# A change to a kernel

A Trainium2 kernel in raw Bass. Each change is traced through the code before it is run; then its result is given, and at the end why.

## The inputs

The reference program's inputs, by name, type and shape:

~~~text
x: float32 [2048, 256]
adj: int32 [2048, 2048]
L0_gnn_in_W: float32 [256, 256]
L0_gnn_in_b: float32 [256]
L0_gnn_out_W: float32 [256, 256]
L0_gnn_out_b: float32 [256]
L0_gnn_r_W: float32 [256, 768]
L0_gnn_r_b: float32 [256]
L0_gnn_z_W: float32 [256, 768]
L0_gnn_z_b: float32 [256]
L0_gnn_h_W: float32 [256, 768]
L0_gnn_h_b: float32 [256]
L0_gnn_o1_W: float32 [256, 256]
L0_gnn_o1_b: float32 [256]
L0_gnn_o2_W: float32 [256, 256]
L0_gnn_o2_b: float32 [256]
L1_gnn_w_self: float32 [256, 256]
L1_gnn_w_neigh: float32 [256, 256]
~~~

## The kernel

This version passes the check below. Parts that the changes do not touch are left out, as marked.

~~~python
from contextlib import ExitStack
import concourse.bass as bass
from concourse import mybir
ALU = mybir.AluOpType
ACT = mybir.ActivationFunctionType
AX = mybir.AxisListType
F32 = mybir.dt.float32
F16 = mybir.dt.float16
I32 = mybir.dt.int32
P = 128
N = 2048
D = 256
STEPS = 5
TILES = N // P
CHUNK = 512
CHUNKS = N // CHUNK
PER_CHUNK = CHUNK // P
FT = D // P
KT = 3 * FT
UNITS = 3 * FT
R, Z, H = 0, 1, 2
HI, LO = 0, 1
EPS = 1e-5
STATE_SCALE = 2.0 ** 11
TH_SCALE = 2.0 ** 15
EXP_MASK = 0x7F800000
MANT = 2.0 ** 23
RSQRT_GUESS = 0x5F3759DF
def gnn_kernel(nc, x, adj, in_W, in_b, out_W, out_b, r_W, r_b, z_W, z_b, h_W, h_b,
               o1_W, o1_b, o2_W, o2_b, w_self, w_neigh, out):
    ctx = ExitStack()
    with ctx:
        ctx.enter_context(nc.allow_non_contiguous_dma(reason="biases as columns, 256 numbers each"))
        def sb(name, shape, dt):
            return ctx.enter_context(nc.sbuf_tensor(name, shape, dt))
        def sem(name):
            return ctx.enter_context(nc.semaphore(name))
# ... lines 38 to 45 left out
        ident = sb("ident", [P, P], F32)
# ... lines 47 to 74 left out
        DB = D + 1
# ... lines 76 to 82 left out
        head_n = late[:, 12288:14336].rearrange("p (w g d) -> p w g d", w=4, g=FT)
# ... lines 84 to 86 left out
        wsum_all = late[:, 16128:16384]
# ... lines 88 to 97 left out
        psum = ctx.enter_context(nc.psum_tensor("psum", [P, 8, CHUNK], F32))
        bank = [psum[:, i, :] for i in range(8)]
# ... lines 100 to 141 left out
        state_new = sem("state_new")
# ... lines 143 to 148 left out
        ones_ready = sem("ones_ready")
# ... lines 150 to 152 left out
        head_scaled = sem("head_scaled")
        head_turned = sem("head_turned")
# ... lines 155 to 160 left out
        th_split = sem("th_split")
        norm_ready = sem("norm_ready")
        h2t_hi = sem("h2t_hi")
        h2t_split = sem("h2t_split")
        wsum_summed = sem("wsum_summed")
        wsum_ready = sem("wsum_ready")
        th_summed = sem("th_summed")
        th_ready = sem("th_ready")
        o2_summed = sem("o2_summed")
        o2_taken = sem("o2_taken")
        h2_ready = sem("h2_ready")
        h2_turned = sem("h2_turned")
# ... lines 173 to 179 left out
        N_WEIGHT_DMAS = 3 + 2 + 2
        DEG_SPLIT = 1152
        def chunk_of(c):
            return slice(c * CHUNK, (c + 1) * CHUNK)
        def adj_moving(g, jt, c):
            if g < FT:
                return AT16[:, PER_CHUNK * c:PER_CHUNK * (c + 1), jt, :]
            return A16[:, jt, chunk_of(c)]
        def uv_slot(c, g):
            return c % 2 if g == 0 else g + 1
        GROUPS = [(Z, 0, 4), (Z, 1, 5), (R, 0, 6), (R, 1, 7), (H, 0, 4), (H, 1, 5)]
        G = len(GROUPS)
        UV = 2 * FT
        TH_BANKS = [(0, 1), (2, 3)]
        OUT_BANKS = [6, 7, 4, 5]
        H2_BANKS = [(0, 1), (2, 4), (5, 0), (1, 2)]
        TURNS = [(0, 1), (2, 3), (0, 1), (6, 7)]
        DEG_BANKS = [6, 7, 6, 7, 4, 5, 6, 7]
        X_SLOT = [0, 0, 1, 1]
        X_BANKS = [0, 6, 2, 0]
        TURN_AT, COMBINE_AT, SCALE_AT, BACK_AT, LOW_AT = 1, 2, 3, 4, 5
        def unit_at(slot, stage):
            return [slot - stage] if 0 <= slot - stage < UNITS else []
        DEG_SLOTS = {9: 0, 10: 1, 13: 2}
        PRODUCTS = {s: [(2, range(s - 1, s))] for s in range(4, TILES)}
        PRODUCTS[3] = [(2, range(0, 3))]
        for s, piece in enumerate([(0, range(0, 4)), (0, range(4, 8)), (0, range(8, 12)), (0, range(12, TILES)),
                                   (3, range(0, 8)), (1, range(0, 4)), (1, range(4, 8))], 7):
            PRODUCTS[s].append(piece)
        CAST_IN = {s: [s + 1] for s in range(5)}
        CAST_IN[5] = [6, 7]
        CAST_IN.update({s: [s + 2] for s in range(6, TILES - 2)})
        PRODUCTS_LEFT = [(1, range(8, TILES)), (2, [TILES - 1]), (3, range(8, TILES))]
        block = ctx.enter_context(nc.Block())
        @block.sync
        def _(sp):
            for c in range(CHUNKS):
                sp.dma_start(xs[:, 4 * c:4 * c + 4, :],
                             x[chunk_of(c), :].rearrange("(t p) d -> p t d", p=P)).then_inc(x_loaded[c], 16)
            def load_gate_weights():
                for q, src in enumerate((r_W, z_W, h_W)):
                    sp.dma_start(wst[:, 2 * q:2 * q + 2, :],
                                 src.rearrange("(m p) k -> p m k", p=P)).then_inc(weights_loaded, 16)
                for s, (src, b) in enumerate(((in_W, in_b), (out_W, out_b))):
                    sp.dma_start(inw[:, s, :, 0:D],
                                 src.rearrange("(k p) d -> p k d", p=P)).then_inc(weights_loaded, 16)
                    sp.dma_start(inw[:, s, :, D:DB],
                                 b.rearrange("(k p a) -> p k a", p=P, a=1)).then_inc(weights_loaded, 16)
            for it in range(TILES):
                if it >= 2:
                    sp.wait_ge(adj_cast, it - 1)
                sp.dma_start(a_in[:, it % 2, :], adj[it * P:(it + 1) * P, :]).then_inc(adj_loaded[it % 2], 16)
                if it == 0:
                    load_gate_weights()
                if it == 3:
                    for q, src in enumerate((r_b, z_b, h_b)):
                        sp.dma_start(gate_b[:, 2 * q:2 * q + 2],
                                     src.rearrange("(m p) -> p m", p=P)).then_inc(biases_loaded, 16)
                    sp.dma_start(o1b[:, :], o1_b.rearrange("(m p) -> p m", p=P)).then_inc(biases_loaded, 16)
            sp.wait_ge(uv_summed, STEPS * CHUNKS * UV)
            for w, src in enumerate((o1_W, o2_W, w_self, w_neigh)):
                sp.dma_start(head_n[:, w, :, :], src.rearrange("(g p) d -> p g d", p=P)).then_inc(head_loaded, 16)
            sp.dma_start(o2b_all, o2_b.rearrange("(a d) -> a d", a=1).broadcast_to([P, D])).then_inc(head_loaded, 16)
            for c in range(CHUNKS):
                sp.dma_start(xr[:, 4 * c:4 * c + 4, :],
                             x[chunk_of(c), :].rearrange("(t p) d -> p t d", p=P)).then_inc(xr_loaded, 16)
            for b in range(2 * CHUNKS):
                sp.wait_ge(out_ready, b + 1)
                sp.dma_start(out[2 * b * P:(2 * b + 2) * P, :].rearrange("(t p) d -> p t d", p=P),
                             x1[:, 2 * b:2 * b + 2, :]).then_inc(stored, 16)
            sp.wait_ge(stored, 16 * 2 * CHUNKS)
        @block.gpsimd
        def _(pool):
            nc.gpsimd.memset(ident[:, :], 0.0).then_inc(ident_zeroed, 1)
            nc.gpsimd.memset(ones16[:, :], 1.0)
            pool.wait_ge(ident_zeroed, 1)
            nc.gpsimd.affine_select(out=ident[:, :], in_=ident[:, :], compare_op=ALU.not_equal, fill=1.0,
                                    base=0, pattern=[[-1, P]], channel_multiplier=1).then_inc(ident_ready, 1)
            pool.wait_ge(ident_ready, 1)
            nc.gpsimd.tensor_copy(ident16[:, :], ident[:, :]).then_inc(ident16_ready, 1)
            left = slice(0, DEG_SPLIT)
            nc.gpsimd.memset(deg_out[:, left], 0.0).then_inc(deg_added, 1)
            for it in range(TILES):
                for c in range(CHUNKS):
                    if X_SLOT[c] == it:
                        pool.wait_ge(h0_ready, c + 1)
                        rows = slice(4 * c, 4 * c + 4)
                        nc.gpsimd.tensor_scalar(state_n[:, HI, rows, :], xs[:, rows, :], STATE_SCALE, None,
                                                ALU.mult).then_inc(h0_hi, 1)
                pool.wait_ge(adj_cast, it + 1)
                pool.wait_ge(deg_added, it + 1)
                nc.gpsimd.tensor_tensor(deg_out[:, left], deg_out[:, left], A16[:, it, left],
                                        ALU.add).then_inc(deg_added, 1)
            pool.wait_ge(uv_summed, STEPS * CHUNKS * UV)
            pool.wait_ge(uv_used, STEPS * CHUNKS - 1)
            nc.gpsimd.memset(ones32, 1.0).then_inc(ones_ready, 1)
            pool.wait_ge(head_loaded, 16 * 5)
            pool.wait_ge(xr_loaded, 16 * CHUNKS)
            for t in range(TILES):
                nc.gpsimd.tensor_tensor(xr[:, t, :], xr[:, t, :], o2b_all, ALU.add).then_inc(xb_ready, 1)
        @block.scalar
        def _(act):
            def cast(it):
                act.wait_ge(adj_loaded[it % 2], 16 * (it // 2 + 1))
                if it == TILES - 4:
                    act.wait_ge(x_turned, CHUNKS)
                    act.wait_ge(node_split, 2 * CHUNKS)
                nc.scalar.activation(A16[:, it, :], a_in[:, it % 2, :], ACT.Copy,
                                     accum_out=deg_col[:, it:it + 1]).then_inc(adj_cast, 1)
            cast(0)
            for it in range(TILES):
                for c in range(CHUNKS):
                    if X_SLOT[c] == it:
                        b = X_BANKS[c]
                        act.wait_ge(x_turned, c + 1)
                        nc.scalar.activation(state_t[:, :, chunk_of(c)], psum[:, b:b + 2, :],
                                             ACT.Copy).then_inc(state_new, FT)
                for ahead in CAST_IN.get(it, ()):
                    cast(ahead)
                for u in unit_at(it, TURN_AT):
# ... lines 300 to 302 left out
                    nc.scalar.activation(wt[:, u % 2, :, :], bank[0].rearrange("p (k n) -> p k n", k=4),
                                         ACT.Copy).then_inc(wt_ready, 1)
                for u in unit_at(it, COMBINE_AT):
                    act.wait_ge(w_combined, u + 1)
                    nc.scalar.activation(wst[:, u, 0:2 * D].rearrange("p (i d) -> p i d", i=2), psum[:, 6:8, 0:D],
                                         ACT.Copy)
                    nc.scalar.activation(c_gate[:, u, :], psum[:, 6:8, D], ACT.Copy).then_inc(cw_ready, 1)
                for u in unit_at(it, BACK_AT):
                    q, m = divmod(u, FT)
# ... lines 312 to 315 left out
                    nc.scalar.activation(W16[:, HI, q, 4:6, cols],
                                         bank[3][:, 0:2 * P].rearrange("p (k n) -> p k n", n=P),
                                         ACT.Copy).then_inc(w_hi, 1)
                if it in DEG_SLOTS:
                    c = DEG_SLOTS[it]
                    act.wait_ge(deg_maxed, c + 1)
                    nc.scalar.activation(deg_in[:, chunk_of(c)], bank[DEG_BANKS[c]],
                                         ACT.Copy).then_inc(deg_ready, 1)
            for i in range(CHUNKS - 1, 2 * CHUNKS):
                act.wait_ge(deg_maxed, i + 1)
                dst = deg_in[:, chunk_of(i)] if i < CHUNKS else deg_out[:, chunk_of(i - CHUNKS)]
                nc.scalar.activation(dst, bank[DEG_BANKS[i]], ACT.Copy).then_inc(deg_ready, 1)
            def split_state(t, c):
                for f in range(FT):
                    act.wait_ge(state_new, t * (CHUNKS * FT) + FT * c + f + 1)
                    nc.scalar.activation(ss[:, HI, f, :], state_t[:, f, chunk_of(c)], ACT.Copy,
                                         scale=k_scale[:, 0:1]).then_inc(s_hi, 1)
            def split_uv(t, c, g):
                act.wait_ge(uv_summed, t * (CHUNKS * UV) + UV * c + g + 1)
                user = c - 1 if g == 0 else c
                if user >= 1:
                    act.wait_ge(uv_used, t * CHUNKS + user)
                nc.scalar.activation(uv[:, uv_slot(c, g), HI, :], bank[g], ACT.Copy,
                                     scale=u_scale[:, 0:1]).then_inc(uv_hi, 1)
            def split_nodes(t, c):
                for j, b in enumerate(TURNS[c]):
                    act.wait_ge(turned, t * (2 * CHUNKS) + 2 * c + j + 1)
                    nc.scalar.activation(state_n[:, HI, 4 * c + 2 * j:4 * c + 2 * j + 2, :],
                                         bank[b].rearrange("p (t d) -> p t d", d=D), ACT.Copy,
                                         scale=STATE_SCALE).then_inc(node_hi, 1)
            def switch_on(t, c, n):
                q, m, b = GROUPS[n]
                u = FT * q + m
                act.wait_ge(gate_biased, t * (CHUNKS * G) + G * c + n + 1)
                dst = zt[:, m, :] if q == Z else bank[b]
                nc.scalar.activation(dst, bank[b], ACT.Tanh if q == H else ACT.Sigmoid,
                                     bias=gate_b[:, u:u + 1], scale=inv[:, u:u + 1]).then_inc(gate_on, 1)
            def split_rs(t, c):
                act.wait_ge(gate_summed, t * (CHUNKS * G) + G * c + 4)
                for f in range(FT):
                    act.wait_ge(rs_ready, t * (CHUNKS * FT) + FT * c + f + 1)
                    nc.scalar.activation(ss[:, HI, f, :], bank[6 + f], ACT.Copy,
                                         scale=k_scale[:, 0:1]).then_inc(rs_hi, 1)
            def split_final(c):
                act.wait_ge(state_new, STEPS * CHUNKS * FT + FT * (c + 1))
                nc.scalar.activation(fin[:, c, HI, :, :], state_t[:, :, chunk_of(c)], ACT.Copy,
                                     scale=STATE_SCALE).then_inc(final_hi, 1)
            def turned_heads():
                act.wait_ge(head_scaled, 1)
                for w in range(3):
                    act.wait_ge(head_turned, w + 1)
                    nc.scalar.activation(head_t[:, HI, w, :, :], bank[w].rearrange("p (k d) -> p k d", k=FT),
                                         ACT.Copy, scale=head_scale[:, w:w + 1]).then_inc(head_hi, 1)
                act.wait_ge(head_turned, 4)
                act.wait_ge(uv_used, STEPS * CHUNKS)
                nc.scalar.activation(neigh_t, bank[3].rearrange("p (k d) -> p k d", k=FT),
                                     ACT.Copy).then_inc(neigh_ready, 1)
            def hidden_on(c):
                for g, b in enumerate(TH_BANKS[c % 2]):
                    act.wait_ge(th_summed, FT * c + g + 1)
                    nc.scalar.activation(bank[b], bank[b], ACT.Tanh, bias=o1b[:, g:g + 1],
                                         scale=head_inv[:, 0:1]).then_inc(th_ready, 1)
                for g, b in enumerate(TH_BANKS[c % 2]):
                    act.wait_ge(th_ready, FT * c + g + 1)
                    nc.scalar.activation(th[:, HI, g, chunk_of(c)], bank[b], ACT.Copy,
                                         scale=TH_SCALE).then_inc(th_hi, 1)
            def step(t, final):
                for c in range(CHUNKS):
                    last = c == CHUNKS - 1
                    if not last:
                        split_uv(t, c + 1, 0)
                    for n in range(4):
                        switch_on(t, c, n)
                        if last and n < 3:
                            split_final(n) if final else split_nodes(t, n)
                    split_rs(t, c)
                    if not last:
                        split_uv(t, c + 1, 1)
                    elif final:
                        turned_heads()
                        hidden_on(0)
                    switch_on(t, c, 4)
                    switch_on(t, c, 5)
                    if not last:
                        split_state(t, c + 1)
                        split_uv(t, c + 1, 2)
                        split_uv(t, c + 1, 3)
                if not final:
                    split_state(t + 1, 0)
                    split_nodes(t, CHUNKS - 1)
                    for g in range(UV):
                        split_uv(t + 1, 0, g)
            act.wait_ge(u_scale_ready, 1)
            for g in range(UV):
                split_uv(0, 0, g)
            act.wait_ge(scales_ready, 1)
            act.wait_ge(biases_loaded, 16 * 4)
            split_state(0, 0)
            with act.Fori(0, STEPS - 1) as t:
                step(t, False)
            step(STEPS - 1, True)
            split_final(CHUNKS - 1)
            for c in range(1, CHUNKS):
                hidden_on(c)
            act.wait_ge(wsum_summed, 1)
            nc.scalar.activation(wsum_all, bank[3][:, 0:D], ACT.Copy).then_inc(wsum_ready, 1)
            def normalise(c):
                act.wait_ge(norm_ready, c // 2 + 1)
                for j in range(4 * c, 4 * c + 4):
                    ins = nc.scalar.activation(h2[:, j, :], x1[:, j, :], ACT.Relu, bias=shift[:, j:j + 1],
                                               scale=rstd[:, j:j + 1])
                ins.then_inc(h2_ready, 1)
            def turned_h2(c):
                for f, b in enumerate(H2_BANKS[c]):
                    act.wait_ge(h2_turned, FT * c + f + 1)
                    nc.scalar.activation(h2t[:, HI, f, chunk_of(c)], bank[b], ACT.Copy,
                                         scale=STATE_SCALE).then_inc(h2t_hi, 1)
            def park(c):
                act.wait_ge(h2col_ready, c + 1)
                for b in range(2 * c, 2 * c + 2):
                    act.wait_ge(self_summed, b + 1)
                    nc.scalar.activation(h2[:, 2 * b:2 * b + 2, :],
                                         bank[OUT_BANKS[b % 4]].rearrange("p (t d) -> p t d", d=D),
                                         ACT.Copy, scale=head_inv[:, 2:3]).then_inc(self_parked, 1)
            normalise(0)
            normalise(1)
            turned_h2(0)
            turned_h2(1)
            normalise(2)
            normalise(3)
            park(0)
            turned_h2(2)
            turned_h2(3)
            for c in range(1, CHUNKS):
                park(c)
        @block.vector
        def _(dve):
            chain = [0]
            def link(ins):
                chain[0] += 1
                ins.then_inc(dve_chain, 1)
                dve.wait_ge(dve_chain, chain[0])
            def inverse_root(sl):
# ... lines 459 to 469 left out
            def power_of_two(dst, src, exponent):
                link(nc.vector.tensor_scalar(dst.bitcast(I32), src.bitcast(I32), EXP_MASK, None, ALU.bitwise_and))
                link(nc.vector.tensor_scalar(dst.bitcast(I32), dst.bitcast(I32), -1.0, (exponent + 254) * MANT,
                                             ALU.mult, ALU.add))
# ... lines 474 to 555 left out
            def split_final(c):
                dve.wait_ge(final_hi, c + 1)
                nc.vector.scalar_tensor_tensor(fin[:, c, LO, :, :], state_t[:, :, chunk_of(c)], STATE_SCALE,
                                               fin[:, c, HI, :, :], ALU.mult, ALU.subtract).then_inc(final_split, 1)
            def max_heads():
                dve.wait_ge(head_loaded, 16 * 5)
                nc.vector.tensor_reduce(head_max, head_n[:, 0:3, :, :].rearrange("p w g d -> p w (g d)"), AX.X,
                                        ALU.max, apply_absolute_value=True).then_inc(head_maxed, 1)
            def scale_heads():
                dve.wait_ge(head_max_summed, 1)
                link(nc.vector.tensor_scalar(head_max, bank[3][:, 0:3], 2.0 ** -100, None, ALU.max))
                power_of_two(head_scale, head_max, 14)
                link(nc.vector.reciprocal(head_inv, head_scale))
                nc.vector.tensor_scalar(head_inv[:, 1:2], head_inv[:, 1:2], 1.0 / TH_SCALE, None, ALU.mult)
                nc.vector.tensor_scalar(head_inv[:, 2:3], head_inv[:, 2:3], 1.0 / STATE_SCALE, None, ALU.mult)
                nc.vector.tensor_scalar(head_inv[:, 0:1], head_inv[:, 0:1], 1.0 / STATE_SCALE, None,
                                        ALU.mult).then_inc(head_scaled, 1)
            def split_heads():
                for w in range(3):
                    dve.wait_ge(head_hi, w + 1)
                    nc.vector.scalar_tensor_tensor(head_t[:, LO, w, :, :], bank[w].rearrange("p (k d) -> p k d", k=FT),
                                                   head_scale[:, w:w + 1], head_t[:, HI, w, :, :],
                                                   ALU.mult, ALU.subtract).then_inc(head_split, 1)
            def split_hidden(c):
                for g, b in enumerate(TH_BANKS[c % 2]):
                    dve.wait_ge(th_hi, FT * c + g + 1)
                    nc.vector.scalar_tensor_tensor(th[:, LO, g, chunk_of(c)], bank[b], TH_SCALE,
                                                   th[:, HI, g, chunk_of(c)],
                                                   ALU.mult, ALU.subtract).then_inc(th_split, 1)
            LINKS = CHUNKS * (G + 2 * FT)
            links = [0]
            def step_link(t, ins):
                links[0] += 1
                ins.then_inc(step_chain, 1)
                dve.wait_ge(step_chain, t * LINKS + links[0])
            def split_state(t, c):
                for f in range(FT):
                    dve.wait_ge(s_hi, t * (CHUNKS * FT) + FT * c + f + 1)
                    nc.vector.scalar_tensor_tensor(ss[:, LO, f, :], state_t[:, f, chunk_of(c)],
                                                   k_scale[:, 0:1], ss[:, HI, f, :],
                                                   ALU.mult, ALU.subtract).then_inc(s_split, 1)
            def split_uv(t, c, g):
                dve.wait_ge(uv_hi, t * (CHUNKS * UV) + UV * c + g + 1)
                slot = uv_slot(c, g)
                nc.vector.scalar_tensor_tensor(uv[:, slot, LO, :], bank[g], u_scale[:, 0:1],
                                               uv[:, slot, HI, :], ALU.mult, ALU.subtract).then_inc(uv_split, 1)
            def split_nodes(t, c):
                for j, b in enumerate(TURNS[c]):
                    dve.wait_ge(node_hi, t * (2 * CHUNKS) + 2 * c + j + 1)
                    rows = slice(4 * c + 2 * j, 4 * c + 2 * j + 2)
                    nc.vector.scalar_tensor_tensor(state_n[:, LO, rows, :],
                                                   bank[b].rearrange("p (t d) -> p t d", d=D),
                                                   STATE_SCALE, state_n[:, HI, rows, :],
                                                   ALU.mult, ALU.subtract).then_inc(node_split, 1)
            def add_degrees(t, c, n):
                q, m, b = GROUPS[n]
                u = FT * q + m
                dve.wait_ge(gate_summed, t * (CHUNKS * G) + G * c + n + 1)
                step_link(t, nc.vector.scalar_tensor_tensor(bank[b], deg_in[:, chunk_of(c)],
                                                            c_gate[:, u, 0:1], bank[b], ALU.mult, ALU.add))
                nc.vector.scalar_tensor_tensor(bank[b], deg_out[:, chunk_of(c)], c_gate[:, u, 1:2],
                                               bank[b], ALU.mult, ALU.add).then_inc(gate_biased, 1)
            def reset_state(t, c, f):
                dve.wait_ge(gate_on, t * (CHUNKS * G) + G * c + 2 + f + 1)
                nc.vector.tensor_tensor(bank[6 + f], bank[6 + f], state_t[:, f, chunk_of(c)],
                                        ALU.mult).then_inc(rs_ready, 1)
            def split_rs(t, c):
                for f in range(FT):
                    dve.wait_ge(rs_hi, t * (CHUNKS * FT) + FT * c + f + 1)
                    nc.vector.scalar_tensor_tensor(ss[:, LO, f, :], bank[6 + f], k_scale[:, 0:1],
                                                   ss[:, HI, f, :], ALU.mult, ALU.subtract).then_inc(rs_split, 1)
            def update(t, c, f):
                dve.wait_ge(gate_on, t * (CHUNKS * G) + G * c + 4 + f + 1)
                h = bank[4 + f]
                st = state_t[:, f, chunk_of(c)]
                step_link(t, nc.vector.tensor_tensor(h, h, st, ALU.subtract))
                step_link(t, nc.vector.tensor_tensor(h, h, zt[:, f, :], ALU.mult))
                nc.vector.tensor_tensor(st, h, st, ALU.add).then_inc(state_new, 1)
            def step(t, final):
                links[0] = 0
                for c in range(CHUNKS):
                    last = c == CHUNKS - 1
                    if not last:
                        split_uv(t, c + 1, 0)
                    for n in range(4):
                        add_degrees(t, c, n)
                        if n >= 2:
                            reset_state(t, c, n - 2)
                        if last and n < 3:
                            split_final(n) if final else split_nodes(t, n)
                        if last and n == 2 and final:
                            max_heads()
                    split_rs(t, c)
                    if not last:
                        split_uv(t, c + 1, 1)
                    elif final:
                        scale_heads()
                        split_heads()
                        split_hidden(0)
                    add_degrees(t, c, 4)
                    add_degrees(t, c, 5)
                    update(t, c, 0)
                    update(t, c, 1)
                    if not last:
                        split_state(t, c + 1)
                        split_uv(t, c + 1, 2)
                        split_uv(t, c + 1, 3)
                if not final:
                    split_state(t + 1, 0)
                    split_nodes(t, CHUNKS - 1)
                    for g in range(UV):
                        split_uv(t + 1, 0, g)
# ... lines 668 to 670 left out
            split_state(0, 0)
            with dve.Fori(0, STEPS - 1) as t:
                step(t, False)
            step(STEPS - 1, True)
            def first_layer(c):
                for j in range(2):
                    b = 2 * c + j
                    dve.wait_ge(xb_ready, 2 * b + 2)
                    dve.wait_ge(o2_summed, b + 1)
                    rows = slice(2 * b, 2 * b + 2)
                    ins = nc.vector.scalar_tensor_tensor(x1[:, rows, :],
                                                         bank[OUT_BANKS[b % 4]].rearrange("p (t d) -> p t d", d=D),
                                                         head_inv[:, 1:2], xr[:, rows, :], ALU.mult, ALU.add)
                    ins.then_inc(o2_taken, 1)
                dve.wait_ge(o2_taken, 2 * c + 2)
                for j in range(4):
                    ins = nc.vector.bn_stats(stats[:, j, :], x1[:, 4 * c + j, :])
                link(ins)
                for j in range(4):
                    ins = nc.vector.bn_aggr(mv[:, 4 * c + j, :], stats[:, j, :])
                link(ins)
            def norms(pair):
                sl = slice(8 * pair, 8 * pair + 8)
                inverse_root(sl)
                nc.vector.scalar_tensor_tensor(shift[:, sl], mv[:, sl, 0], -1.0, rstd[:, sl],
                                               ALU.mult, ALU.mult).then_inc(norm_ready, 1)
            def split_column(c):
                sl = slice(4 * c, 4 * c + 4)
                dve.wait_ge(h2_ready, c + 1)
                link(nc.vector.tensor_scalar(h2col[:, sl, 0], h2[:, sl, 0], STATE_SCALE, None, ALU.mult))
                nc.vector.scalar_tensor_tensor(h2col[:, sl, 1], h2[:, sl, 0], STATE_SCALE, h2col[:, sl, 0],
                                               ALU.mult, ALU.subtract).then_inc(h2col_ready, 1)
            def split_h2(c):
                for f, b in enumerate(H2_BANKS[c]):
                    dve.wait_ge(h2t_hi, FT * c + f + 1)
                    nc.vector.scalar_tensor_tensor(h2t[:, LO, f, chunk_of(c)], bank[b], STATE_SCALE,
                                                   h2t[:, HI, f, chunk_of(c)],
                                                   ALU.mult, ALU.subtract).then_inc(h2t_split, 1)
            split_final(CHUNKS - 1)
            split_hidden(1)
            first_layer(0)
            split_hidden(2)
            first_layer(1)
            split_hidden(3)
            norms(0)
            split_column(0)
            split_column(1)
            first_layer(2)
            first_layer(3)
            norms(1)
            split_h2(0)
            split_h2(1)
            split_column(2)
            split_column(3)
            split_h2(2)
            split_h2(3)
            dve.wait_ge(s_summed, 1)
            link(nc.vector.tensor_reduce(s_col[:, :], bank[3][:, 0:2 * TILES].rearrange("p (t s) -> p t s", s=2),
                                         AX.X, ALU.add))
            link(nc.vector.tensor_scalar(deg_col[:, :], deg_col[:, :], 0.0, 1.0 / STATE_SCALE, ALU.is_gt, ALU.mult))
            link(nc.vector.tensor_tensor(s_col[:, :], s_col[:, :], deg_col[:, :], ALU.mult))
            dve.wait_ge(wsum_ready, 1)
            flat = "p t d -> p (t d)"
            for b in range(2 * CHUNKS):
                dve.wait_ge(self_parked, b + 1)
                for n in (2 * b, 2 * b + 1):
                    ins = nc.vector.scalar_tensor_tensor(h2[:, n, :], wsum_all, s_col[:, n:n + 1], h2[:, n, :],
                                                         ALU.mult, ALU.add)
                link(ins)
                rows = slice(2 * b, 2 * b + 2)
                nc.vector.scalar_tensor_tensor(x1[:, rows, :].rearrange(flat), h2[:, rows, :].rearrange(flat), 0.0,
                                               x1[:, rows, :].rearrange(flat), ALU.max, ALU.add).then_inc(out_ready, 1)
        @block.tensor
        def _(pe):
            mm = nc.tensor.matmul
            def sum_group(c, g, tiles):
                f = g % FT
# ... lines 748 to 754 left out
            for it in range(TILES):
# ... lines 756 to 764 left out
                for c in range(CHUNKS):
                    if X_SLOT[c] == it:
                        pe.wait_ge(h0_ready, c + 1)
                        if c == 3:
                            pe.wait_ge(state_new, FT)
                        for f in range(FT):
                            for j in range(4):
# ... lines 772 to 774 left out
                for u in unit_at(it, TURN_AT):
                    if u == 0:
                        pe.wait_ge(weights_loaded, 16 * N_WEIGHT_DMAS)
                        pe.wait_ge(state_new, FT * CHUNKS)
                    else:
                        pe.wait_ge(wt_ready, u)
# ... lines 781 to 830 left out
            def whole_group(t, c, g):
                pe.wait_ge(uv_split, t * (CHUNKS * UV) + UV * (c - 1) + g + 1)
                sum_group(c, g, range(TILES))
            def gate_terms(t, c, n, kts, first, final):
                q, m, b = GROUPS[n]
                for i, k in enumerate(kts):
# ... lines 837 to 844 left out
            def gates_rz(t, c, n):
                if n < 2:
                    pe.wait_ge(state_new, (t + 1) * (CHUNKS * FT) + FT * c + n - 1)
                if n == 0:
                    pe.wait_ge(s_split, t * (CHUNKS * FT) + FT * (c + 1))
                gate_terms(t, c, n, (4, 5, 0, 1, 2, 3), True, True).then_inc(gate_summed, 1)
            def gates_h_uv(t, c):
                for n in (4, 5):
                    pe.wait_ge(gate_on, t * (CHUNKS * G) + G * c + n - 3)
                    last = gate_terms(t, c, n, (0, 1, 2, 3), True, False)
                last.then_inc(uv_used, 1)
            def gates_h_rs(t, c):
                for n in (4, 5):
                    for f in range(FT):
                        pe.wait_ge(rs_split, t * (CHUNKS * FT) + FT * c + f + 1)
                        last = gate_terms(t, c, n, (UV + f,), False, f == FT - 1)
                    last.then_inc(gate_summed, 1)
            def turn(t, c):
                pe.wait_ge(state_new, (t + 1) * (CHUNKS * FT) + FT * (c + 1))
                for j, b in enumerate(TURNS[c]):
                    for k in range(2):
                        for f in range(FT):
                            jt = 4 * c + 2 * j + k
                            last = nc.tensor.transpose(bank[b][:, k * D + f * P:k * D + (f + 1) * P],
                                                       state_t[:, f, jt * P:(jt + 1) * P], ident[:, :])
                    last.then_inc(turned, 1)
            def turn_heads():
                pe.wait_ge(uv_split, STEPS * CHUNKS * UV)
                pe.wait_ge(head_loaded, 16 * 5)
                pe.wait_ge(head_maxed, 1)
                pe.wait_ge(ones_ready, 1)
                mm(bank[3][:, 0:3], ones32, head_max, start=True, stop=True).then_inc(head_max_summed, 1)
                for w in range(4):
                    if w == 3:
                        pe.wait_ge(head_scaled, 1)
                    for k in range(FT):
                        for g in range(FT):
                            last = nc.tensor.transpose(bank[w][:, k * D + g * P:k * D + (g + 1) * P],
                                                       head_n[:, w, g, k * P:(k + 1) * P], ident[:, :])
                    last.then_inc(head_turned, 1)
            def three_passes(dst, w, k, x):
                for j, (wp, xp) in enumerate(((HI, HI), (HI, LO), (LO, HI))):
                    last = mm(dst, x[xp], head_t[:, wp, w, k, :],
                              start=(k == 0 and j == 0), stop=(k == FT - 1 and j == 2))
                return last
            def first_layer_hidden(c):
                pe.wait_ge(head_split, 2 if c == 0 else 3)
                if c == 1:
                    pe.wait_ge(neigh_ready, 1)
                pe.wait_ge(final_split, c + 1)
                if c >= 2:
                    pe.wait_ge(th_split, FT * (c - 1))
                for g, b in enumerate(TH_BANKS[c % 2]):
                    for k in range(FT):
                        for j, (wp, xp) in enumerate(((HI, HI), (LO, HI), (HI, LO))):
                            last = mm(bank[b], head_t[:, wp, 0, k, g * P:(g + 1) * P], fin[:, c, xp, k, :],
                                      start=(k == 0 and j == 0), stop=(k == FT - 1 and j == 2))
                    last.then_inc(th_summed, 1)
            def step(t, final):
                for c in range(CHUNKS):
                    last_chunk = c == CHUNKS - 1
                    if not last_chunk:
                        whole_group(t, c + 1, 0)
                    for n in range(4):
                        gates_rz(t, c, n)
                        if last_chunk and n < 3 and not final:
                            if n == 0:
                                pe.wait_ge(uv_split, t * (CHUNKS * UV) + UV * c + 2)
                            elif n == 1:
                                pe.wait_ge(uv_split, t * (CHUNKS * UV) + UV * c + 4)
                            else:
                                pe.wait_ge(node_split, (t + 1) * (2 * CHUNKS) + 2)
                            turn(t, n)
                    if last_chunk and final:
                        turn_heads()
                    gates_h_uv(t, c)
                    if not last_chunk:
                        whole_group(t, c + 1, 1)
                    elif final:
                        first_layer_hidden(0)
                    gates_h_rs(t, c)
                    if not last_chunk:
                        whole_group(t, c + 1, 2)
                        whole_group(t, c + 1, 3)
                if not final:
                    pe.wait_ge(node_split, (t + 1) * (2 * CHUNKS) + 2 * (CHUNKS - 1))
                    for g in range(UV):
                        if g == UV - 1:
                            turn(t, CHUNKS - 1)
                        sum_group(0, g, range(0, TILES - 4))
                    pe.wait_ge(node_split, (t + 2) * (2 * CHUNKS))
                    for g in range(UV):
                        sum_group(0, g, range(TILES - 4, TILES))
            with pe.Fori(0, STEPS - 1) as t:
                step(t, False)
            step(STEPS - 1, True)
            def first_layer_out(c):
                pe.wait_ge(th_split, FT * (c + 1))
                for j in range(2):
                    b = 2 * c + j
                    if b == 2:
                        pe.wait_ge(state_new, (STEPS + 1) * (CHUNKS * FT))
                    if b >= 4:
                        pe.wait_ge(o2_taken, b - 3)
                    for i in range(2):
                        n = 2 * b + i
                        for k in range(FT):
                            last = three_passes(bank[OUT_BANKS[b % 4]][:, i * D:(i + 1) * D], 1, k,
                                                [th[:, h, k, n * P:(n + 1) * P] for h in (HI, LO)])
                    last.then_inc(o2_summed, 1)
            def turn_h2(c):
                pe.wait_ge(h2_ready, c + 1)
                for f, b in enumerate(H2_BANKS[c]):
                    if b in OUT_BANKS:
                        pe.wait_ge(o2_taken, OUT_BANKS.index(b) + 5)
                    elif c >= 2:
                        pe.wait_ge(h2t_split, c)
                    for j in range(4):
                        last = nc.tensor.transpose(bank[b][:, j * P:(j + 1) * P],
                                                   h2[:, 4 * c + j, f * P:(f + 1) * P], ident[:, :])
                    last.then_inc(h2_turned, 1)
            def sum_neighbours(c):
                pe.wait_ge(h2col_ready, c + 1)
                for jt in range(4 * c, 4 * c + 4):
                    for it in range(TILES):
                        last = mm(bank[3][:, 2 * it:2 * it + 2], AT16[:, it, jt, :], h2col[:, jt, :],
                                  start=(jt == 0 and it == 0), stop=(jt == TILES - 1), skip_group_check=True)
                if c == CHUNKS - 1:
                    last.then_inc(s_summed, 1)
            def own_term(c):
                pe.wait_ge(h2t_split, FT * (c + 1))
                if c == 1:
                    pe.wait_ge(h2t_split, 5)
                for j in range(2):
                    b = 2 * c + j
                    if b < 4:
                        pe.wait_ge(o2_taken, 4 + b + 1)
                    else:
                        pe.wait_ge(self_parked, b - 3)
                    for i in range(2):
                        n = 2 * b + i
                        for k in range(FT):
                            last = three_passes(bank[OUT_BANKS[b % 4]][:, i * D:(i + 1) * D], 2, k,
                                                [h2t[:, h, k, n * P:(n + 1) * P] for h in (HI, LO)])
                    last.then_inc(self_summed, 1)
            first_layer_hidden(1)
            first_layer_out(0)
            first_layer_hidden(2)
            first_layer_out(1)
            first_layer_hidden(3)
            first_layer_out(2)
            pe.wait_ge(th_split, FT * CHUNKS)
            pe.wait_ge(ones_ready, 1)
            for k in range(FT):
                last = mm(bank[3][:, 0:D], ones32, neigh_t[:, k, :], start=(k == 0), stop=(k == FT - 1))
            last.then_inc(wsum_summed, 1)
            first_layer_out(3)
            turn_h2(0)
            pe.wait_ge(wsum_ready, 1)
            sum_neighbours(0)
            turn_h2(1)
            sum_neighbours(1)
            own_term(0)
            turn_h2(2)
            sum_neighbours(2)
            turn_h2(3)
            sum_neighbours(3)
            for c in range(1, CHUNKS):
                own_term(c)
_INS = ['x', 'adj', 'L0_gnn_in_W', 'L0_gnn_in_b', 'L0_gnn_out_W', 'L0_gnn_out_b', 'L0_gnn_r_W', 'L0_gnn_r_b',
        'L0_gnn_z_W', 'L0_gnn_z_b', 'L0_gnn_h_W', 'L0_gnn_h_b', 'L0_gnn_o1_W', 'L0_gnn_o1_b', 'L0_gnn_o2_W',
        'L0_gnn_o2_b', 'L1_gnn_w_self', 'L1_gnn_w_neigh']
def kernel(**inputs):
    import numpy as np
    import concourse.bacc as bacc
    from concourse.bass_utils import run_bass_kernel_spmd
    nc = bacc.Bacc("TRN2", target_bir_lowering=False, num_devices=1)
    arrays, args = {}, []
    for name in _INS:
        a = np.ascontiguousarray(inputs[name])
        arrays[name + "_dram"] = a
        args.append(nc.dram_tensor(name + "_dram", a.shape, mybir.dt.from_np(a.dtype), kind="ExternalInput").ap())
    out = nc.dram_tensor("out_dram", (N, D), F32, kind="ExternalOutput").ap()
# ... lines 1028 to 1031 left out
~~~

## The check

Each version is built for the chip and then run in the instruction-level simulator with its race detector on. The run must end, and the outputs must be finite and agree with the reference within bounds. A version can fail by a data race, a semaphore race, a deadlock, NaN or inf, wrong values, a read of memory that it has not written, or a refusal by the build. The simulator fills memory that was never written with NaN and refuses most reads of bytes that still belong to an earlier tile. The race detector takes semaphore waits and drains, with what follows from them, as order. Queue order serves between TensorE's matmuls and transposes, except in the row-tile case below; on another engine it does not order a compute instruction's write after an earlier compute instruction's read, whatever the distance. It also counts as data races, when nothing orders them, two engines on one PSUM bank and 32-partition quadrant, reads included; two matmuls from different row tiles of one tiling mode into one bank and quadrant; and two Pool instructions in which different Q7 cores both read or both write the same 16 partitions, the cores being counted from each operand's start partition. A wait on an engine's compute instruction covers its earlier compute instructions. Most reads of SBUF or PSUM bytes last written under another tensor's name are refused, padding included.

## Change 1, to the kernel above

~~~diff
--- before.py
+++ after.py
@@ -190,8 +190,9 @@
         GROUPS = [(Z, 0, 4), (Z, 1, 5), (R, 0, 6), (R, 1, 7), (H, 0, 4), (H, 1, 5)]
         G = len(GROUPS)
         UV = 2 * FT
-        TH_BANKS = [(0, 1), (2, 3)]
-        OUT_BANKS = [6, 7, 4, 5]
+        TH_BANKS = [(0, 1), (2, 3), (4, 5), (0, 1)]
+        OUT_BANKS = [6, 7, 2, 3, 4, 5, 6, 7]
+        OWN_BANKS = [6, 7, 4, 5]
         H2_BANKS = [(0, 1), (2, 4), (5, 0), (1, 2)]
         TURNS = [(0, 1), (2, 3), (0, 1), (6, 7)]
         DEG_BANKS = [6, 7, 6, 7, 4, 5, 6, 7]
@@ -371,11 +372,11 @@
                 nc.scalar.activation(neigh_t, bank[3].rearrange("p (k d) -> p k d", k=FT),
                                      ACT.Copy).then_inc(neigh_ready, 1)
             def hidden_on(c):
-                for g, b in enumerate(TH_BANKS[c % 2]):
+                for g, b in enumerate(TH_BANKS[c]):
                     act.wait_ge(th_summed, FT * c + g + 1)
                     nc.scalar.activation(bank[b], bank[b], ACT.Tanh, bias=o1b[:, g:g + 1],
                                          scale=head_inv[:, 0:1]).then_inc(th_ready, 1)
-                for g, b in enumerate(TH_BANKS[c % 2]):
+                for g, b in enumerate(TH_BANKS[c]):
                     act.wait_ge(th_ready, FT * c + g + 1)
                     nc.scalar.activation(th[:, HI, g, chunk_of(c)], bank[b], ACT.Copy,
                                          scale=TH_SCALE).then_inc(th_hi, 1)
@@ -393,7 +394,6 @@
                         split_uv(t, c + 1, 1)
                     elif final:
                         turned_heads()
-                        hidden_on(0)
                     switch_on(t, c, 4)
                     switch_on(t, c, 5)
                     if not last:
@@ -414,11 +414,11 @@
             with act.Fori(0, STEPS - 1) as t:
                 step(t, False)
             step(STEPS - 1, True)
+            hidden_on(0)
+            hidden_on(1)
             split_final(CHUNKS - 1)
-            for c in range(1, CHUNKS):
-                hidden_on(c)
-            act.wait_ge(wsum_summed, 1)
-            nc.scalar.activation(wsum_all, bank[3][:, 0:D], ACT.Copy).then_inc(wsum_ready, 1)
+            hidden_on(2)
+            hidden_on(3)
             def normalise(c):
                 act.wait_ge(norm_ready, c // 2 + 1)
                 for j in range(4 * c, 4 * c + 4):
@@ -435,18 +435,19 @@
                 for b in range(2 * c, 2 * c + 2):
                     act.wait_ge(self_summed, b + 1)
                     nc.scalar.activation(h2[:, 2 * b:2 * b + 2, :],
-                                         bank[OUT_BANKS[b % 4]].rearrange("p (t d) -> p t d", d=D),
+                                         bank[OWN_BANKS[b % 4]].rearrange("p (t d) -> p t d", d=D),
                                          ACT.Copy, scale=head_inv[:, 2:3]).then_inc(self_parked, 1)
             normalise(0)
             normalise(1)
             turned_h2(0)
+            act.wait_ge(wsum_summed, 1)
+            nc.scalar.activation(wsum_all, bank[3][:, 0:D], ACT.Copy).then_inc(wsum_ready, 1)
             turned_h2(1)
             normalise(2)
             normalise(3)
-            park(0)
             turned_h2(2)
             turned_h2(3)
-            for c in range(1, CHUNKS):
+            for c in range(CHUNKS):
                 park(c)
         @block.vector
         def _(dve):
@@ -577,7 +578,7 @@
                                                    head_scale[:, w:w + 1], head_t[:, HI, w, :, :],
                                                    ALU.mult, ALU.subtract).then_inc(head_split, 1)
             def split_hidden(c):
-                for g, b in enumerate(TH_BANKS[c % 2]):
+                for g, b in enumerate(TH_BANKS[c]):
                     dve.wait_ge(th_hi, FT * c + g + 1)
                     nc.vector.scalar_tensor_tensor(th[:, LO, g, chunk_of(c)], bank[b], TH_SCALE,
                                                    th[:, HI, g, chunk_of(c)],
@@ -651,7 +652,6 @@
                     elif final:
                         scale_heads()
                         split_heads()
-                        split_hidden(0)
                     add_degrees(t, c, 4)
                     add_degrees(t, c, 5)
                     update(t, c, 0)
@@ -679,7 +679,7 @@
                     dve.wait_ge(o2_summed, b + 1)
                     rows = slice(2 * b, 2 * b + 2)
                     ins = nc.vector.scalar_tensor_tensor(x1[:, rows, :],
-                                                         bank[OUT_BANKS[b % 4]].rearrange("p (t d) -> p t d", d=D),
+                                                         bank[OUT_BANKS[b]].rearrange("p (t d) -> p t d", d=D),
                                                          head_inv[:, 1:2], xr[:, rows, :], ALU.mult, ALU.add)
                     ins.then_inc(o2_taken, 1)
                 dve.wait_ge(o2_taken, 2 * c + 2)
@@ -706,17 +706,18 @@
                     nc.vector.scalar_tensor_tensor(h2t[:, LO, f, chunk_of(c)], bank[b], STATE_SCALE,
                                                    h2t[:, HI, f, chunk_of(c)],
                                                    ALU.mult, ALU.subtract).then_inc(h2t_split, 1)
+            split_hidden(0)
+            split_hidden(1)
             split_final(CHUNKS - 1)
-            split_hidden(1)
             first_layer(0)
             split_hidden(2)
             first_layer(1)
             split_hidden(3)
             norms(0)
+            first_layer(2)
             split_column(0)
+            first_layer(3)
             split_column(1)
-            first_layer(2)
-            first_layer(3)
             norms(1)
             split_h2(0)
             split_h2(1)
@@ -874,14 +875,14 @@
                 pe.wait_ge(head_maxed, 1)
                 pe.wait_ge(ones_ready, 1)
                 mm(bank[3][:, 0:3], ones32, head_max, start=True, stop=True).then_inc(head_max_summed, 1)
-                for w in range(4):
-                    if w == 3:
-                        pe.wait_ge(head_scaled, 1)
-                    for k in range(FT):
-                        for g in range(FT):
-                            last = nc.tensor.transpose(bank[w][:, k * D + g * P:k * D + (g + 1) * P],
-                                                       head_n[:, w, g, k * P:(k + 1) * P], ident[:, :])
-                    last.then_inc(head_turned, 1)
+                for w in range(3):
+                    turn_head(w)
+            def turn_head(w):
+                for k in range(FT):
+                    for g in range(FT):
+                        last = nc.tensor.transpose(bank[w][:, k * D + g * P:k * D + (g + 1) * P],
+                                                   head_n[:, w, g, k * P:(k + 1) * P], ident[:, :])
+                last.then_inc(head_turned, 1)
             def three_passes(dst, w, k, x):
                 for j, (wp, xp) in enumerate(((HI, HI), (HI, LO), (LO, HI))):
                     last = mm(dst, x[xp], head_t[:, wp, w, k, :],
@@ -892,9 +893,11 @@
                 if c == 1:
                     pe.wait_ge(neigh_ready, 1)
                 pe.wait_ge(final_split, c + 1)
-                if c >= 2:
-                    pe.wait_ge(th_split, FT * (c - 1))
-                for g, b in enumerate(TH_BANKS[c % 2]):
+                if c == 2:
+                    pe.wait_ge(state_new, (STEPS + 1) * (CHUNKS * FT))
+                if c == 3:
+                    pe.wait_ge(th_split, FT)
+                for g, b in enumerate(TH_BANKS[c]):
                     for k in range(FT):
                         for j, (wp, xp) in enumerate(((HI, HI), (LO, HI), (HI, LO))):
                             last = mm(bank[b], head_t[:, wp, 0, k, g * P:(g + 1) * P], fin[:, c, xp, k, :],
@@ -915,13 +918,11 @@
                             else:
                                 pe.wait_ge(node_split, (t + 1) * (2 * CHUNKS) + 2)
                             turn(t, n)
-                    if last_chunk and final:
-                        turn_heads()
                     gates_h_uv(t, c)
                     if not last_chunk:
                         whole_group(t, c + 1, 1)
                     elif final:
-                        first_layer_hidden(0)
+                        turn_heads()
                     gates_h_rs(t, c)
                     if not last_chunk:
                         whole_group(t, c + 1, 2)
@@ -942,23 +943,21 @@
                 pe.wait_ge(th_split, FT * (c + 1))
                 for j in range(2):
                     b = 2 * c + j
-                    if b == 2:
-                        pe.wait_ge(state_new, (STEPS + 1) * (CHUNKS * FT))
-                    if b >= 4:
-                        pe.wait_ge(o2_taken, b - 3)
+                    if b >= 6:
+                        pe.wait_ge(o2_taken, b - 5)
                     for i in range(2):
                         n = 2 * b + i
                         for k in range(FT):
-                            last = three_passes(bank[OUT_BANKS[b % 4]][:, i * D:(i + 1) * D], 1, k,
+                            last = three_passes(bank[OUT_BANKS[b]][:, i * D:(i + 1) * D], 1, k,
                                                 [th[:, h, k, n * P:(n + 1) * P] for h in (HI, LO)])
                     last.then_inc(o2_summed, 1)
             def turn_h2(c):
                 pe.wait_ge(h2_ready, c + 1)
                 for f, b in enumerate(H2_BANKS[c]):
-                    if b in OUT_BANKS:
-                        pe.wait_ge(o2_taken, OUT_BANKS.index(b) + 5)
+                    if c < 3 and b in OUT_BANKS:
+                        pe.wait_ge(o2_taken, OUT_BANKS.index(b) + 1)
                     elif c >= 2:
-                        pe.wait_ge(h2t_split, c)
+                        pe.wait_ge(h2t_split, FT * (c - 2) + f)
                     for j in range(4):
                         last = nc.tensor.transpose(bank[b][:, j * P:(j + 1) * P],
                                                    h2[:, 4 * c + j, f * P:(f + 1) * P], ident[:, :])
@@ -977,39 +976,39 @@
                     pe.wait_ge(h2t_split, 5)
                 for j in range(2):
                     b = 2 * c + j
-                    if b < 4:
-                        pe.wait_ge(o2_taken, 4 + b + 1)
-                    else:
+                    if b < 2:
+                        pe.wait_ge(o2_taken, 6 + b + 1)
+                    elif b >= 4:
                         pe.wait_ge(self_parked, b - 3)
                     for i in range(2):
                         n = 2 * b + i
                         for k in range(FT):
-                            last = three_passes(bank[OUT_BANKS[b % 4]][:, i * D:(i + 1) * D], 2, k,
+                            last = three_passes(bank[OWN_BANKS[b % 4]][:, i * D:(i + 1) * D], 2, k,
                                                 [h2t[:, h, k, n * P:(n + 1) * P] for h in (HI, LO)])
                     last.then_inc(self_summed, 1)
+            pe.wait_ge(head_scaled, 1)
+            turn_head(3)
+            first_layer_hidden(0)
             first_layer_hidden(1)
+            first_layer_hidden(2)
             first_layer_out(0)
-            first_layer_hidden(2)
             first_layer_out(1)
             first_layer_hidden(3)
             first_layer_out(2)
-            pe.wait_ge(th_split, FT * CHUNKS)
-            pe.wait_ge(ones_ready, 1)
+            first_layer_out(3)
+            turn_h2(0)
+            pe.wait_ge(o2_taken, 4)
             for k in range(FT):
                 last = mm(bank[3][:, 0:D], ones32, neigh_t[:, k, :], start=(k == 0), stop=(k == FT - 1))
             last.then_inc(wsum_summed, 1)
-            first_layer_out(3)
-            turn_h2(0)
+            turn_h2(1)
             pe.wait_ge(wsum_ready, 1)
-            sum_neighbours(0)
-            turn_h2(1)
-            sum_neighbours(1)
-            own_term(0)
-            turn_h2(2)
-            sum_neighbours(2)
-            turn_h2(3)
-            sum_neighbours(3)
-            for c in range(1, CHUNKS):
+            for c in range(2):
+                sum_neighbours(c)
+            for c in range(2, CHUNKS):
+                turn_h2(c)
+                sum_neighbours(c)
+            for c in range(CHUNKS):
                 own_term(c)
 _INS = ['x', 'adj', 'L0_gnn_in_W', 'L0_gnn_in_b', 'L0_gnn_out_W', 'L0_gnn_out_b', 'L0_gnn_r_W', 'L0_gnn_r_b',
         'L0_gnn_z_W', 'L0_gnn_z_b', 'L0_gnn_h_W', 'L0_gnn_h_b', 'L0_gnn_o1_W', 'L0_gnn_o1_b', 'L0_gnn_o2_W',
~~~

### Trace

**Step 1. The hunks in order.**
- Tables: TH_BANKS gets four entries, OUT_BANKS eight, and OWN_BANKS [6,7,4,5] is new.
- ACT `hidden_on` and DVE `split_hidden`: indexed by c. `hidden_on(0)` and `split_hidden(0)` leave the step.
- ACT tail: hidden 0, hidden 1, `split_final(3)`, hidden 2, hidden 3. The `wsum_all` copy moves behind `turned_h2(0)`, and all parks go last, reading OWN_BANKS.
- DVE tail: `split_hidden(0)` and `split_hidden(1)` come first. `first_layer(2)` and `first_layer(3)` now interleave with `split_column`.
- PE `turn_heads`: heads 0 to 2 only, placed after `gates_h_uv`. `turn_head(3)` follows the step.
- PE waits: new ones in `first_layer_hidden`, `first_layer_out`, `turn_h2` and `own_term`.
- PE tail: reordered. The wsum matmul follows `turn_h2(0)`, and its th_split and ones_ready waits go.

**Step 2. Can the moved turn_heads deadlock?** In the last step at c=3, PE runs `gates_h_uv`, which waits for gate_on of n=0 and 1; ACT supplies those before `split_rs`. Then `turn_heads` waits uv_split 80 (5·4·4, the last from c=2), head_loaded, head_maxed (DVE at n=2) and ones_ready. DVE runs `split_rs`, then `scale_heads`, which waits only on head_max_summed. PE `gates_h_rs` needs rs_split, which DVE issues before `scale_heads`.

ACT `turned_heads` stops at `act.wait_ge(head_turned, 4)`, now supplied after the step. PE reaches it after `gates_h_rs` and `pe.wait_ge(head_scaled, 1)`, neither of which needs ACT past that point. ACT then does `switch_on` 4 and 5. There is no cycle.

**Step 3. Is bank 3 free for turn_head(3)?** DVE reads `bank[3][:, 0:3]` in a linked instruction before the one that increments head_scaled. PE waits for head_scaled, so the bank is free. `turn_head` is defined before any call happens, so the name resolves. Head 3's 512 columns are copied by ACT into `neigh_t` after head_turned 4 and uv_used 20.

**Step 4. Banks of the hidden layer.**
- c=0, banks 0 and 1: head_split 2 means that DVE has read heads 0 and 1, and each DVE read followed ACT's head_hi.
- c=1, banks 2 and 3: head_split 3 covers bank 2, neigh_ready 1 covers bank 3.
- c=2, banks 4 and 5: `state_new` reaches (5+1)·8 = 48 only at the last `update`, whose final read is bank 5. ACT's `switch_on` precedes it through gate_on.
- c=3, banks 0 and 1: th_split 2 closes `split_hidden(0)`, both f.

Are ACT's in-place tanh writes ordered after its own older reads of those banks? Bank 0: th_hi, th_split 2, PE, th_summed 7, then the write. Banks 2 to 5 run through head_split, neigh_ready and state_new in the same way. Semaphores order them rather than the queue alone.

**Step 5. final_split 4 against the new order.** PE `first_layer_hidden(3)` needs final_split 4. ACT runs hidden 0, hidden 1, then `split_final(3)` on state_new 48; DVE splits 0 and 1, then does `split_final(3)`. Those need th_summed 1 to 4, issued by PE before `first_layer_hidden(3)`. `first_layer_out(0)` needs th_split 2 and `first_layer_out(1)` needs 4; both arrive. DVE `first_layer(0)` needs o2_summed 2, already issued by then. The chain moves.

**Step 6. First-layer output banks.**
- b=0,1 on banks 6,7: the readers were the two `split_rs`, and `gates_h_rs` waited rs_split 40.
- b=2,3 on banks 2,3: th_split 4 covers `split_hidden(1)`.
- b=4,5 on banks 4,5: th_split 6 covers `split_hidden(2)`.
- b=6,7 on banks 6,7: `pe.wait_ge(o2_taken, b - 5)` gives 1 and 2, the reads of b=0 and b=1.

DVE reads `bank[OUT_BANKS[b]]`, the same index that PE writes, so values match.

**Step 7. turn_h2.** OUT_BANKS.index takes the first match.
- c=0, banks 0,1: neither branch waits; `split_hidden(3)` was their reader and `first_layer_out(3)` waited th_split 8.
- c=1: bank 2 has index 2, o2_taken 3; bank 4 has index 4, o2_taken 5. Both are the right reads.
- c=2: bank 5 has o2_taken 6; bank 0 at f=1 waits h2t_split 1, the split of c=0 f=0.
- c=3: bank 1 waits h2t_split 2 (c=0 f=1); bank 2, kept from the first branch by `c < 3`, waits 3 (c=1 f=0).

Every old reader is covered.

**Step 8. Bank 3 at the end.** The wsum matmul waits o2_taken 4, the read of b=3 in bank 3. Its removed th_split wait is met by `first_layer_out(3)`, and ones_ready by `turn_heads`. `sum_neighbours(0)` waits wsum_ready, so ACT has read the bank. The Trainium skill says in its PSUM page that a first_mm write clears the bits of the whole bank in the quadrants written: the one start at jt=0, it=0 does so, and until s_summed no other matmul or transpose lands in bank 3 (`turn_h2(2)` and `turn_h2(3)` use 5, 0, 1, 2).

**Step 9. Cycle in the tail?** ACT: normalise 0 and 1 on norm_ready 1, `turned_h2(0)`, wsum, `turned_h2(1)`, normalise 2 and 3 on norm_ready 2. PE `turn_h2(1)` needs h2_ready 2 and o2_taken 5; DVE `first_layer(2)` follows `norms(0)` and needs o2_summed 6, issued before `turn_h2(0)`. DVE then does `split_column(0)`, `first_layer(3)`, `split_column(1)`, `norms(1)`. `split_h2(1)` needs h2t_hi 4, from `turned_h2(1)`. `split_column(2)` needs h2_ready 3, with no PE dependency beyond h2_turned 4. `turn_h2(2)`, `sum_neighbours(2)` and `turn_h2(3)` follow. No loop.

**Step 10. own_term and park.** b=0,1 wait o2_taken 7 and 8 for banks 6,7. b=2,3 have no o2_taken wait: bank 4 was last read by the split of c=1 f=1 (h2t_split 4), bank 5 by c=2 f=0, and `pe.wait_ge(h2t_split, 5)` closes both. b=4 to 7 wait self_parked 1 to 4, banks 6,7,4,5 in order.

Park overwrites h2 chunk c after h2col_ready c+1, and self_summed follows all transposes. DVE's late h2 writes follow self_parked. ACT's x1 reads also precede it.

**Step 11. Aliases.** Part of the storage layout (lines 76 to 97) is left out, and `neigh_t` and `ones32` are now read after the first h2 writes. Printed lines show no overlap: `head_n` (12288 to 14336) and `wsum_all` (16128 to 16384) are disjoint. h2t still follows all th reads, since `turn_h2(0)` follows `first_layer_out(3)`. In DVE's new order, stats reuse is still separated by `link`. `inverse_root` is partly left out.

**Step 12. Weighing.** No printed line gives a fault. The riskiest new access is `own_term(1)` into banks 4 and 5 without an o2_taken wait, closed by `pe.wait_ge(h2t_split, 5)`. The residue is the unseen placement of `neigh_t` and `ones32`. The forecast is a pass.

Verdict before the run: it passes the check (chance of passing: 83 in 100).

### Result

The version passed the check.

## Why change 1 passed

A near version deadlocked:

~~~text
DeadlockException: Deadlock detected!
simulate(): machine quiescent with 43 timeline(s) still parked — deadlock:
  core 0 I-108: parked on SemWait { wait: SyncWait { sync_type: semaphore, id: 182, ant_name: Some("out_ready"), wait_mode: sem_ge_imm, wait_value: Some(1), wait_reg: None }, receive_overhead_ns: 0 }
  core 0 I-1968: parked on SemWait { wait: SyncWait { sync_type: semaphore, id: 175, ant_name: Some("h2_ready"), wait_mode: sem_ge_imm, wait_value: Some(1), wait_reg: None }, receive_overhead_ns: 7 }
[cut]
~~~

From that version to this one:

~~~diff
--- before.py
+++ after.py
@@ -420,6 +420,4 @@
             hidden_on(2)
             hidden_on(3)
-            act.wait_ge(wsum_summed, 1)
-            nc.scalar.activation(wsum_all, bank[3][:, 0:D], ACT.Copy).then_inc(wsum_ready, 1)
             def normalise(c):
                 act.wait_ge(norm_ready, c // 2 + 1)
@@ -443,4 +441,6 @@
             normalise(1)
             turned_h2(0)
+            act.wait_ge(wsum_summed, 1)
+            nc.scalar.activation(wsum_all, bank[3][:, 0:D], ACT.Copy).then_inc(wsum_ready, 1)
             turned_h2(1)
             normalise(2)
~~~

It holds because ACT reaches the `wsum_summed` wait only after it has fed the matmul that raises it. Change 1 moves the PE sum over `neigh_t` behind `turn_h2(0)`, which begins with `pe.wait_ge(h2_ready, c + 1)`, that is `h2_ready` 1. Only ACT's `normalise(0)` gives that count. In this version ACT runs `normalise(0)`, `normalise(1)`, `turned_h2(0)`, then `act.wait_ge(wsum_summed, 1)`, so the PE can reach the matmul.

The near version kept the wait and the `wsum_all` copy before the normalise calls. ACT then waited for `wsum_summed`, the PE for `h2_ready`, and neither could move. The message shows I-1968 parked on `h2_ready` at value 1, a wait that stands both on the PE in `turn_h2(0)` and on DVE in `split_column(0)` (the printed lines do not tell which of the two it is), and I-108 on `out_ready` 1, the output store starved downstream. ACT's own parked line is in the cut part.

In the kernel before the change the same early ACT wait was safe: there the PE issued the sum before `first_layer_out(3)` and `turn_h2(0)`.

The rule comes from the code and the message: an engine's queue stops at its wait, so the increment must not depend on work queued behind it. `sum_neighbours(0)` still waits for `wsum_ready`, so bank 3 is read first.

On a chip. No chip run of this version is shown, and a pass in the simulator leaves that open.

The trace in hindsight. The forecast was right. Step 9 decided it: it lists ACT's order with wsum after `turned_h2(0)` and finds no loop. It does not write out the pair that the near version broke, `wsum_summed` behind `h2_ready` 1, and step 12 ranks `own_term(1)` as riskiest instead. Recounted: `uv_split` 80, `state_new` 48, `rs_split` 40, `th_summed` 7, and the `turn_h2` and `own_term` thresholds all agree with the code. Step 11 rested on left-out layout lines for `neigh_t` and `ones32`; the pass settles for the simulator that their later read does no damage.

To carry over. When a producer on one engine is moved behind a wait, find the engine that meets that wait and check that its own wait for the producer stands after the increment, not before it.
